# A change to a kernel

A Trainium2 kernel in raw Bass. Each change is traced through the code before it is run; then its result is given, and at the end why.

## The inputs

The reference program's inputs, by name, type and shape:

~~~text
x: float32 [32, 64, 256]
ctx_2048: float32 [32, 64, 256]
L0_xattn_Wh: float32 [2, 128, 128]
L0_xattn_wg_w: float32 [256, 256]
L0_xattn_wo_w: float32 [256, 256]
L0_xattn_gn_gamma: float32 [256]
L0_xattn_gn_beta: float32 [256]
L0_ffn_gate_w: float32 [16, 256]
L0_ffn_w_gate: float32 [16, 176, 256]
L0_ffn_w_up: float32 [16, 176, 256]
L0_ffn_w_down: float32 [16, 256, 176]
L1_ffn_gate_w: float32 [16, 256]
L1_ffn_expert_up_w: float32 [16, 352, 256]
L1_ffn_expert_down_w: float32 [16, 256, 176]
L1_ffn_shared_up_w: float32 [704, 256]
L1_ffn_shared_down_w: float32 [256, 352]
~~~

## The kernel

This version passes the check below. Parts that the changes do not touch are left out, as marked.

~~~python
from contextlib import ExitStack
import numpy as np
import concourse.bass as bass
from concourse import mybir
F32 = mybir.dt.float32
F32R = mybir.dt.float32r
BF16 = mybir.dt.bfloat16
ALU = mybir.AluOpType
ACT = mybir.ActivationFunctionType
AX = mybir.AxisListType.X
P = 128
B, S, D = 32, 64, 256
TOK = B * S
NT = TOK // P
DK = D // P
BLK = 512
NBLK = TOK // BLK
TPB = BLK // P
E = 16
HID = 176
SHARED = 352
EXPERT_SLABS = E * HID // P
NM = (EXPERT_SLABS, -(-(E * HID + SHARED) // P))
ROWS = 16
HALF = P // ROWS
HALF_SLABS = HID // ROWS
TOPK = (6, 4)
GROUPS, TOPG = 4, 2
HEADS, HD = 16, 16
RH = 2
PAIRS = HEADS // 2
HPH = HEADS // DK
SPREAD_ACT = 5
VW = 2 * (HD + 1)
WCOLS = 3 * DK * P
LN_EPS, GN_EPS = 1e-5, 1e-3
MASKED = -10000.0
RAW, UNROLL = 4, 4
PREP_STEPS = 13
STATS_FROM = 9
PREP_FROM = (8, 7)
PIECES = 2
def retention_mixture_layers(nc, x_d, ctxT_d, ctxV_d, wh_d, wg_d, wo_d, gamma_d, beta_d, router_d,
                             w0_d, w1_d, sel_d, identf_d, identb_d, dmask_d, dup_d, head_mask_d,
                             cbig_d, floor_d, out_d):
    w_d = (w0_d, w1_d)
    with ExitStack() as ctx:
        def sb(name, shape, dt=F32):
            return ctx.enter_context(nc.sbuf_tensor(name, shape, dt))
        def sem(name):
            return ctx.enter_context(nc.semaphore(name))
        x = sb("x", [P, NT, D])
        ident = sb("ident", [P, P])
        identb = sb("identb", [P, P], BF16)
        mean_var = sb("mean_var", [P, 4, NT, 2])
        var_eps = sb("var_eps", [P, 4, NT])
        rstd = sb("rstd", [P, 4, NT])
        minus_half = sb("minus_half", [P, NT])
        stats = sb("stats", [P, NT, 6])
        xn = sb("xn", [P, 2, 2, D])
        x_hi = sb("x_hi", [P, 2, DK, BLK], F32R)
        x_lo = sb("x_lo", [P, 2, DK, BLK], F32R)
# ... lines 63 to 72 left out
        def pair_of(at, width):
            return work[:, at:at + 2 * width].rearrange("p (s n) -> p s n", s=2)
        vt, gate, gate_g, gate_b, yn, wy, wyT = (pair_of(2 * D * n, D) for n in range(7))
        sg, sgc, h = (pair_of(2 * BLK * n, BLK) for n in range(3))
# ... lines 77 to 79 left out
        def until_values(width):
            free_at[0] += width
            return val_buf[:, free_at[0] - width:free_at[0]]
        wh = until_values(RH * P).rearrange("p (h n) -> p h n", h=RH)
        wg = until_values(DK * D).rearrange("p (k n) -> p k n", k=DK)
# ... lines 85 to 95 left out
        gn_rstd = sb("gn_rstd", [P, 2])
        head_mask = sb("head_mask", [P, HPH])
        cbig = sb("cbig", [P, BLK], BF16)
        floor = sb("floor", [P, S])
# ... lines 100 to 116 left out
        gmask = sb("gmask", [P, TPB, GROUPS])
        cw = sb("cw", [P, TPB, E])
        cwp = sb("cwp", [P, TPB, P], BF16)
        cwT = sb("cwT", [P, BLK], BF16)
        weights = sb("weights", [P, 2, E // HALF, BLK])
        one = sb("one", [P, BLK])
        w_raw = sb("w_raw", [P, RAW, WCOLS])
        sel = sb("sel", [P, E // HALF, P], BF16)
        w_hi = sb("w_hi", [P, 2, WCOLS], F32R)
        w_lo = sb("w_lo", [P, 2, WCOLS], F32R)
        h_hi = sb("h_hi", [P, 2, BLK], F32R)
        h_lo = sb("h_lo", [P, 2, BLK], F32R)
        psum = ctx.enter_context(nc.psum_tensor("psum", [P, 8, 512], F32))
        bank = [psum[:, i, :] for i in range(8)]
        prep_bank = bank[5]
        def tr_bank(ln, t):
            if ln == 0:
                return bank[t % 2][:, 0:D]
            if ln == 2:
                return bank[0][:, 0:D]
            return bank[0][:, D:2 * D] if (ln, t // TPB) == (3, 0) else prep_bank[:, 0:D]
        def sum_bank(b):
            return psum[:, 6:8, :] if b + 1 < NBLK else psum[:, 2:4, :]
        def logits_at(ln, j):
            at = bank[1] if (ln, j) == (3, 0) else prep_bank
            return at[:, PAIRS * VW:PAIRS * VW + TPB * E].rearrange("p (t e) -> p t e", t=TPB)
        def cwT_at(ln, j):
            if (ln, j) == (3, 0):
                return bank[0].bitcast(BF16)[:, BLK:2 * BLK]
            return prep_bank.bitcast(BF16)[:, 0:BLK]
        x_in = [sem(f"x_in{j}") for j in range(NBLK)]
        ident_in, consts_in, ctx_in, attw_in, vals_in = (sem(n) for n in ("ident_in", "consts_in", "ctx_in", "attw_in", "vals_in"))
        var_ready, rstd_ready, xn_ready, tr_done, tr_evac = (
            [sem(f"{n}{ln}") for ln in range(4)]
            for n in ("var_ready", "rstd_ready", "xn_ready", "tr_done", "tr_evac"))
        memset_done, tr_hi = sem("memset_done"), sem("tr_hi")
        q_done, k_done, q_evac, k_evac, ret_scores, ret_attn, ret_dup, ret_diag = (
            sem(n) for n in ("q_done", "k_done", "q_evac", "k_evac", "ret_scores", "ret_attn", "ret_dup", "ret_diag"))
        v_done, v_evac, g_done, g_relu, gates_ready, o_done, gn_var, gn_ready, wy_ready, wyT_done, wyT_evac, \
            proj_done, x_added = (sem(n) for n in (
                "v_done", "v_evac", "g_done", "g_relu", "gates_ready", "o_done", "gn_var", "gn_ready", "wy_ready",
                "wyT_done", "wyT_evac", "proj_done", "x_added"))
        router_split, logits_done, z_ready, ez_ready, cwp_ready, cwT_done, cwT_evac, weights_done, weights_ready = (
            sem(n) for n in ("router_split", "logits_done", "z_ready", "ez_ready", "cwp_ready", "cwT_done", "cwT_evac",
                             "weights_done", "weights_ready"))
        w_in = [sem(f"w_in{j}") for j in range(RAW)]
        up_hi, down_hi, up_split, down_split, gate_done, up_done, down_done = (
            sem(n) for n in ("up_hi", "down_hi", "up_split", "down_split", "gate_done", "up_done", "down_done"))
        silu_ready, sgc_ready, h_ready, h_hi_ready, h_lo_ready, y_evac, yT_done, y_added = (
            sem(n) for n in ("silu_ready", "sgc_ready", "h_ready", "h_hi_ready", "h_lo_ready", "y_evac",
                             "yT_done", "y_added"))
        keys_act, keys_pool, vals_clear, vals_ready, s_done, s_evac, smax_ready, shifted, probs_ready, pT_done, \
            pT_evac, pv_done, att_added = (sem(n) for n in (
                "keys_act", "keys_pool", "vals_clear", "vals_ready", "s_done", "s_evac", "smax_ready", "shifted",
                "probs_ready", "pT_done", "pT_evac", "pv_done", "att_added"))
        dve_chain, pool_chain, out_done = sem("dve_chain"), sem("pool_chain"), sem("out_done")
        STEPS = NBLK * sum(NM)
        def blocks(layer):
            return [(b, layer * NBLK * NM[0] + b * NM[layer]) for b in range(NBLK)]
        def over_steps(eng, layer, first, step):
            turns = (EXPERT_SLABS - PREP_STEPS - 1) // UNROLL
            peel = EXPERT_SLABS - 1 - turns * UNROLL
            for m in range(peel):
                step(first + m, m, first + m)
            with eng.Fori(0, turns) as turn:
                for u in range(UNROLL):
                    m = turn * UNROLL + (peel + u)
                    step(m + first, m, first + peel + u)
            for m in range(EXPERT_SLABS - 1, NM[layer]):
                step(first + m, m, first + m)
        def piece_of(k):
            n = B // (PIECES * NBLK)
            return slice(n * k, n * (k + 1))
        def keys_of(t, head):
            return keys[:, t % 2, :, :, head], ctxT[:, :, P * t:P * (t + 1)].rearrange("p g (b s) -> p g b s", b=2)
        def preparation(layer, b, m):
            return (2 * layer + 1, b + 1) if isinstance(m, int) and m < PREP_STEPS and b + 1 < NBLK else None
        def at_least(eng, semaphore, value):
            if not isinstance(value, int) or value > 0:
                eng.wait_ge(semaphore, value)
        block = ctx.enter_context(nc.Block())
        @block.sync
        def _(sp):
            sp.dma_start(ident[:], identf_d).then_inc(ident_in, 16)
            for j in range(NBLK):
                sp.dma_start(x[:, TPB * j:TPB * (j + 1), :],
                             x_d[BLK * j:BLK * (j + 1), :].rearrange("(t p) d -> p t d", p=P)).then_inc(x_in[j], 16)
            sp.dma_start(wh, wh_d).then_inc(attw_in, 16)
            sp.dma_start(ctxT[:], ctxT_d).then_inc(ctx_in, 16)
            for dst, src in ((wg, wg_d), (wo, wo_d), (gamma, gamma_d), (beta, beta_d),
                             (dmask, dmask_d), (dup, dup_d)):
                sp.dma_start(dst, src).then_inc(attw_in, 16)
            for dst, src in ((identb[:], identb_d), (sel[:], sel_d), (router[:], router_d), (head_mask[:], head_mask_d), (cbig[:], cbig_d),
                             (floor[:], floor_d)):
                sp.dma_start(dst, src).then_inc(consts_in, 16)
            sp.dma_start(ctxV[:].rearrange("p b i d -> p (b i d)"), ctxV_d).then_inc(vals_in, 16)
            def store(b):
                sp.wait_ge(y_added, NBLK + b + 1)
                sp.dma_start(out_d[BLK * b:BLK * (b + 1), :].rearrange("(t p) d -> p t d", p=P),
                             x[:, TPB * b:TPB * (b + 1), :]).then_inc(out_done, 16)
            def load(n, m, s):
                at_least(sp, down_split, n - (RAW - 1))
                sp.dma_start(w_raw[:, s % RAW, :], w_of[m]).then_inc(w_in[s % RAW], 16)
            for layer in range(2):
                w_of = w_d[layer]
                for b, first in blocks(layer):
                    over_steps(sp, layer, first, load)
                    if layer == 1 and b > 0:
                        store(b - 1)
            store(NBLK - 1)
            sp.wait_ge(out_done, 16 * NBLK)
        @block.gpsimd
        def _(pool):
            count = [0]
            def chain(ins):
                count[0] += 1
                ins.then_inc(pool_chain, 1)
                pool.wait_ge(pool_chain, count[0])
            def norm_scale(ln, j):
                t = slice(TPB * j, TPB * (j + 1))
                pool.wait_ge(var_ready[ln], j + 1)
                chain(pool.tensor_scalar(var_eps[:, ln, t], mean_var[:, ln, t, 1], LN_EPS, None, ALU.add))
                pool.tensor_tensor(rstd[:, ln, t], var_eps[:, ln, t], minus_half[:, t], ALU.pow).then_inc(rstd_ready[ln], 1)
            chain(pool.memset(minus_half[:], -0.5))
            pool.memset(attn_diag, 0.0).then_inc(memset_done, 1)
# ... lines 242 to 250 left out
            for t in range(NT):
                p = t % 2
                if t in (PREP_FROM[0], PREP_FROM[0] + TPB):
                    norm_scale(1, (t - PREP_FROM[0]) // TPB)
                pool.wait_ge(g_relu, t + 1)
                at_least(pool, wy_ready, t - 1)
# ... lines 257 to 262 left out
            def split_up(n, s):
                q, r, up = s % 2, s % RAW, slice(0, 2 * DK * P)
                pool.wait_ge(up_hi, n + 1)
                pool.tensor_tensor(w_lo[:, q, up], w_raw[:, r, up], w_hi[:, q, up], ALU.subtract) \
                    .then_inc(up_split, 1)
            def split_down(n, s):
                q, r, down = s % 2, s % RAW, slice(2 * DK * P, WCOLS)
                pool.wait_ge(down_hi, n + 1)
                pool.tensor_tensor(w_lo[:, q, down], w_raw[:, r, down], w_hi[:, q, down], ALU.subtract) \
                    .then_inc(down_split, 1)
            def values_piece(b, k):
                a, piece = k % 2, PIECES * b + k // 2
                rows, at, seqs = slice(S * a, S * (a + 1)), a * (HD + 1), piece_of(piece)
                pool.wait_ge(vals_clear, piece + 1)
                pool.wait_ge(vals_in, 16)
                pool.tensor_copy(vals[rows, seqs, :, at:at + HD], ctxV[rows, seqs]).then_inc(vals_ready, 1)
                pool.wait_ge(vals_ready, 2 * PIECES * b + k + 1)
            split_up(0, 0)
            for layer in range(2):
                for b, first in blocks(layer):
                    def step(n, m, s):
                        if not (isinstance(n, int) and n == STEPS - 1):
                            split_up(n + 1, s + 1)
                        split_down(n, s)
                        if isinstance(m, int) and m == EXPERT_SLABS - 1 and b + 2 < NBLK:
                            norm_scale(2 * layer + 1, b + 2)
                        if layer == 0 and isinstance(m, int) and 9 <= m < 9 + 2 * PIECES:
                            pool.wait_ge(down_split, n + 1)
                            values_piece(b, m - 9)
                    over_steps(pool, layer, first, step)
                if layer == 0:
                    def spread(t):
                        at_least(pool, s_done, t - 1)
                        for head in range(SPREAD_ACT, HPH):
                            dst, src = keys_of(t, head)
                            mask = head_mask[:, head:head + 1].unsqueeze(2).unsqueeze(3).broadcast_to([P, DK, 2, S])
                            last = pool.tensor_tensor(dst, src, mask, ALU.mult)
                        last.then_inc(keys_pool, 1)
                    norm_scale(2, 0)
                    spread(0)
                    for t in range(NT):
                        if t + 1 < NT:
                            spread(t + 1)
                        if t % TPB == 0 and t // TPB + 1 < NBLK:
                            norm_scale(2, t // TPB + 1)
                        if t in (PREP_FROM[1], PREP_FROM[1] + TPB):
                            norm_scale(3, (t - PREP_FROM[1]) // TPB)
                        pool.wait_ge(smax_ready, t + 1)
                        sc = probs[:, t % 2].rearrange("p (h k) -> p h k", h=HEADS)
# ... lines 312 to 314 left out
        def _(act):
            def high(ln, t):
                act.wait_ge(tr_done[ln], t + 1)
                cols = slice(P * (t % TPB), P * (t % TPB + 1))
                act.copy(x_hi[:, t // TPB % 2, :, cols],
                         tr_bank(ln, t).rearrange("p (k n) -> p k n", k=DK)).then_inc(tr_hi, 1)
            def router_exp(ln, j):
                act.wait_ge(z_ready, NBLK * (ln // 2) + j + 1)
                act.activation(ez[:], z[:], ACT.Exp).then_inc(ez_ready, 1)
            def combine_weights(ln, j):
                act.wait_ge(cwT_done, NBLK * (ln // 2) + j + 1)
                at_least(act, weights_done, NBLK * (ln // 2) + j)
                act.copy(cwT[:], cwT_at(ln, j)).then_inc(cwT_evac, 1)
            def spread_weights(ln, j):
                act.wait_ge(weights_done, NBLK * (ln // 2) + j + 1)
                act.copy(weights[:, j % 2], psum[:, 4:6, :]).then_inc(weights_ready, 1)
            def prepare(ln, j, m):
                if 1 <= m < 1 + TPB:
                    high(ln, TPB * j + m - 1)
                if m == 5:
                    router_exp(ln, j)
                if m == 11:
                    combine_weights(ln, j)
                if m == 12:
                    spread_weights(ln, j)
            def prepare_rest(ln):
                for m in range(11, PREP_STEPS):
                    prepare(ln, 0, m)
            def up_high(n, s):
                q, r, up = s % 2, s % RAW, slice(0, 2 * DK * P)
                act.wait_ge(w_in[r], (n - r) * (16 // RAW) + 16)
                at_least(act, up_done, n - 1)
                act.copy(w_hi[:, q, up], w_raw[:, r, up]).then_inc(up_hi, 1)
            for t in range(NT):
                act.wait_ge(tr_done[0], t + 1)
                act.copy(xT[:, :, P * t:P * (t + 1)],
                         tr_bank(0, t).rearrange("p (k n) -> p k n", k=DK)).then_inc(tr_evac[0], 1)
            for n in range(RH * NBLK):
                hd, j = n // NBLK, n % NBLK
                act.wait_ge(q_done, n + 1)
                act.copy(qT[:, hd, BLK * j:BLK * (j + 1)], bank[2 + n % 2]).then_inc(q_evac, 1)
            for i in range(NT + 3):
                if i < NT:
                    act.wait_ge(v_done, i + 1)
                    at_least(act, o_done, i - 1)
                    act.copy(vt[:, i % 2], bank[3][:, 0:D]).then_inc(v_evac, 1)
                    act.wait_ge(g_done, i + 1)
                    at_least(act, gates_ready, i - 1)
                    act.activation(gate[:, i % 2], bank[2][:, 0:D], ACT.Relu).then_inc(g_relu, 1)
                if i >= 3:
                    j = i - 3
                    act.wait_ge(wyT_done, j + 1)
                    at_least(act, proj_done, j - 1)
                    act.copy(wyT[:, j % 2], bank[4][:, 0:D]).then_inc(wyT_evac, 1)
                if PREP_FROM[0] < i:
                    prepare(1, 0, i - PREP_FROM[0] - 1)
                if i == NT // 2:
                    up_high(0, 0)
            def mixture(layer):
                def sum_to_sbuf(b, through):
                    act.wait_ge(down_done, through)
                    at_least(act, yT_done, NBLK * layer + b)
                    act.copy(ysb, psum[:, 6:8, :]).then_inc(y_evac, 1)
                for b, first in blocks(layer):
                    def step(n, m, s):
                        q, r, down = s % 2, s % RAW, slice(2 * DK * P, WCOLS)
                        if isinstance(m, int) and m == 1 and b > 0:
                            sum_to_sbuf(b - 1, first)
                        if not (isinstance(n, int) and n == STEPS - 1):
                            up_high(n + 1, s + 1)
                        act.wait_ge(gate_done, n + 1)
                        at_least(act, sgc_ready, n - 1)
                        act.activation(sg[:, q], bank[q], ACT.Silu).then_inc(silu_ready, 1)
                        at_least(act, down_done, n - 1)
                        act.copy(w_hi[:, q, down], w_raw[:, r, down]).then_inc(down_hi, 1)
                        if preparation(layer, b, m) and m != 5:
                            prepare(*preparation(layer, b, m), m)
                        act.wait_ge(h_ready, n + 1)
                        act.copy(h_hi[:, q], h[:, q]).then_inc(h_hi_ready, 1)
                        if preparation(layer, b, m) and m == 5:
                            prepare(*preparation(layer, b, m), m)
                    over_steps(act, layer, first, step)
                sum_to_sbuf(NBLK - 1, first + NM[layer])
            prepare_rest(1)
            mixture(0)
            act.wait_ge(yT_done, NBLK)
            def queries(t):
                act.wait_ge(tr_done[2], t + 1)
                at_least(act, s_done, t - 1)
                act.copy(q_t[:, t % 2], tr_bank(2, t).rearrange("p (k n) -> p k n", k=DK)).then_inc(tr_evac[2], 1)
            def spread(t):
                at_least(act, s_done, t - 1)
                for head in range(SPREAD_ACT):
                    dst, src = keys_of(t, head)
                    last = act.activation(dst, src, ACT.Copy, scale=head_mask[:, head:head + 1])
                last.then_inc(keys_act, 1)
            spread(0)
            queries(0)
            for i in range(NT + 2):
                if i >= 2:
                    j = i - 2
                    act.wait_ge(pT_done, j + 1)
                    at_least(act, pv_done, j - 1)
                    act.copy(probsT[:, j % 2], psum[:, 2:4, :].rearrange("p k n -> p (k n)")).then_inc(pT_evac, 1)
                if i + 1 < NT:
                    spread(i + 1)
                    queries(i + 1)
                if 1 <= i <= NT:
                    act.wait_ge(shifted, i)
                    act.activation(probs[:, (i - 1) % 2], probs[:, (i - 1) % 2], ACT.Exp).then_inc(probs_ready, 1)
                if PREP_FROM[1] <= i:
                    prepare(3, 0, i - PREP_FROM[1])
            prepare_rest(3)
            mixture(1)
        @block.vector
        def _(dve):
            count = [0]
            def chain(ins):
                count[0] += 1
                ins.then_inc(dve_chain, 1)
                dve.wait_ge(dve_chain, count[0])
            def norm_stats(ln, j):
                for t in range(TPB * j, TPB * (j + 1)):
                    last = dve.bn_stats(stats[:, t, :], x[:, t, :])
                chain(last)
                for t in range(TPB * j, TPB * (j + 1)):
                    last = dve.bn_aggr(mean_var[:, ln, t, :], stats[:, t, :])
                last.then_inc(var_ready[ln], 1)
            def tile_stats(ln, t):
                chain(dve.bn_stats(stats[:, t, :], x[:, t, :]))
                last = dve.bn_aggr(mean_var[:, ln, t, :], stats[:, t, :])
                if t % TPB == TPB - 1:
                    last.then_inc(var_ready[ln], 1)
            def normalise(ln, t):
                if t % TPB == 0:
                    dve.wait_ge(rstd_ready[ln], t // TPB + 1)
                at_least(dve, tr_done[ln], t - 1)
                dve.tensor_scalar(xn[:, ln % 2, t % 2], x[:, t, :], mean_var[:, ln, t, 0:1], rstd[:, ln, t:t + 1],
                                  ALU.subtract, ALU.mult).then_inc(xn_ready[ln], 1)
            def split_routers():
                chain(dve.tensor_copy(router_hi[:], router[:]))
                dve.tensor_tensor(router_lo[:], router[:], router_hi[:], ALU.subtract).then_inc(router_split, 1)
            def low(ln, t):
                dve.wait_ge(tr_hi, NT * (ln // 2) + t + 1)
                part, cols = t // TPB % 2, slice(P * (t % TPB), P * (t % TPB + 1))
                dve.tensor_tensor(x_lo[:, part, :, cols], tr_bank(ln, t).rearrange("p (k n) -> p k n", k=DK),
                                  x_hi[:, part, :, cols].bitcast(F32), ALU.subtract).then_inc(tr_evac[ln], 1)
            def over(a, n=E):
                return a.unsqueeze(2).broadcast_to([P, TPB, n])
            def router_shift(ln, j):
                dve.wait_ge(logits_done, NBLK * (ln // 2) + j + 1)
                chain(dve.tensor_reduce(zmax[:], logits_at(ln, j), AX, ALU.max))
                dve.tensor_tensor(z[:], logits_at(ln, j), over(zmax[:]), ALU.subtract).then_inc(z_ready, 1)
            scores = cand[:, :, 0:E]
            def router_softmax(ln, j):
                layer = ln // 2
                dve.wait_ge(ez_ready, NBLK * layer + j + 1)
                chain(dve.tensor_reduce(zsum[:], ez[:], AX, ALU.add))
                chain(dve.reciprocal(zrec[:], zsum[:]))
                chain(dve.tensor_tensor(scores, ez[:], over(zrec[:]), ALU.mult))
# ... lines 475 to 490 left out
            def router_choose(ln, j):
                layer = ln // 2
                width = E + 8 - TOPK[layer]
                for t in range(TPB):
                    last = dve.max(top[:, t, :], cand[:, t, 0:width])
                chain(last)
                for t in range(TPB):
                    last = dve.match_replace(left[:, t, 0:width], top[:, t, :], cand[:, t, 0:width], 0.0)
                chain(last)
                chain(dve.tensor_tensor(cw[:], scores, left[:, :, 0:E], ALU.subtract))
            def router_norm(ln, j):
                if ln // 2 == 1:
                    chain(dve.tensor_reduce(zsum[:], cw[:], AX, ALU.add))
                    chain(dve.tensor_scalar(zsum[:], zsum[:], 1e-20, None, ALU.add))
                    chain(dve.reciprocal(zrec[:], zsum[:]))
                    chain(dve.tensor_tensor(cw[:], cw[:], over(zrec[:]), ALU.mult))
            def router_parts(ln, j):
                at_least(dve, cwT_done, NBLK * (ln // 2) + j)
                parts = [cwp[:, :, E * k:E * (k + 1)] for k in range(3)]
                chain(dve.tensor_copy(parts[0], cw[:]))
                chain(dve.tensor_tensor(z[:], cw[:], parts[0], ALU.subtract))
                chain(dve.tensor_copy(parts[1], z[:]))
                dve.tensor_tensor(parts[2], z[:], parts[1], ALU.subtract).then_inc(cwp_ready, 1)
            router_stages = (router_softmax, router_groups, router_choose, router_norm, router_parts)
            def prepare(ln, j, m):
                if 1 <= m < 1 + TPB:
                    low(ln, TPB * j + m - 1)
                if m < TPB:
                    normalise(ln, TPB * j + m)
                if m == 5:
                    router_shift(ln, j)
                for at, stage in enumerate(router_stages):
                    if m == 6 + at:
                        stage(ln, j)
# ... lines 525 to 550 left out
            for i in range(NT + 3):
# ... lines 552 to 557 left out
                    dve.wait_ge(gates_ready, j + 1)
                    at_least(dve, wyT_done, j - 1)
                    chain(dve.tensor_tensor(wy[:, p], yn[:, p], gate_g[:, p], ALU.mult))
                    dve.tensor_tensor(wy[:, p], wy[:, p], gate_b[:, p], ALU.add).then_inc(wy_ready, 1)
                if i < NT:
                    p = i % 2
                    dve.wait_ge(o_done, i + 1)
                    chain(dve.bn_stats(gn_stats[:, p, :], bank[p][:, 0:D]))
                    at_least(dve, gn_ready, i - 1)
                    dve.bn_aggr(gn_mv[:, p, :], gn_stats[:, p, :]).then_inc(gn_var, 1)
                if i >= 3:
                    j = i - 3
                    dve.wait_ge(proj_done, j + 1)
                    dve.tensor_tensor(x[:, j, :], x[:, j, :], bank[6 + j % 2][:, 0:D], ALU.add).then_inc(x_added, 1)
                if PREP_FROM[0] - TPB <= i < PREP_FROM[0] + TPB:
                    dve.wait_ge(x_added, i - 3)
                    tile_stats(1, i - (PREP_FROM[0] - TPB))
                if PREP_FROM[0] <= i:
                    prepare(1, 0, i - PREP_FROM[0])
            def clear_values(piece):
                seqs = piece_of(piece)
                chain(dve.memset(vals[:, seqs], 0.0))
                for a in range(2):
                    rows, at = slice(S * a, S * (a + 1)), a * (HD + 1) + HD
                    last = dve.memset(vals[rows, seqs, :, at:at + 1], 1.0)
                last.then_inc(vals_clear, 1)
            def mixture(layer):
                def weight_of(b, m):
                    if not isinstance(m, int):
                        return weights[:, b % 2, 1]
                    return weights[:, b % 2, m // HALF_SLABS] if m < EXPERT_SLABS else one[:]
                def add_sum(b):
                    dve.wait_ge(yT_done, NBLK * layer + b + 1)
                    xs = x[:, TPB * b:TPB * (b + 1), :].rearrange("p (k t) d -> p k (t d)", k=2)
                    dve.tensor_tensor(xs, xs, sum_bank(b), ALU.add).then_inc(y_added, 1)
                for b, first in blocks(layer):
                    def step(n, m, s):
                        q = s % 2
                        if isinstance(m, int) and m == 1 and b > 0:
                            add_sum(b - 1)
                        dve.wait_ge(silu_ready, n + 1)
                        if isinstance(m, int) and m == 0:
                            dve.wait_ge(weights_ready, NBLK * layer + b + 1)
                        dve.tensor_tensor(sgc[:, q], sg[:, q], weight_of(b, m), ALU.mult).then_inc(sgc_ready, 1)
                        dve.wait_ge(up_done, n + 1)
                        dve.wait_ge(sgc_ready, n + 1)
                        dve.tensor_tensor(h[:, q], sgc[:, q], bank[2 + q], ALU.mult).then_inc(h_ready, 1)
                        if preparation(layer, b, m):
                            prepare(*preparation(layer, b, m), m)
                        if isinstance(m, int) and 0 <= m - STATS_FROM < TPB and b + 2 < NBLK:
                            tile_stats(2 * layer + 1, TPB * (b + 2) + m - STATS_FROM)
                        if layer == 0 and isinstance(m, int) and m in (7, 9):
                            clear_values(PIECES * b + (m - 7) // 2)
                        dve.wait_ge(h_hi_ready, n + 1)
                        at_least(dve, down_done, n - 1)
                        dve.tensor_tensor(h_lo[:, q], h[:, q], h_hi[:, q].bitcast(F32), ALU.subtract) \
                           .then_inc(h_lo_ready, 1)
                    over_steps(dve, layer, first, step)
                if layer == 0:
                    norm_stats(2, 0)
                    for t in range(2):
                        normalise(2, t)
                add_sum(NBLK - 1)
                dve.wait_ge(y_added, NBLK * (layer + 1))
            mixture(0)
            def heads(t):
                return probs[:, t % 2].rearrange("p (h k) -> p h k", h=HEADS)
            for i in range(NT + 2):
                if i < NT:
                    if i % TPB == 0 and i // TPB + 1 < NBLK:
                        norm_stats(2, i // TPB + 1)
                    if i + 2 < NT:
                        normalise(2, i + 2)
                    dve.wait_ge(s_done, i + 1)
                    at_least(dve, pT_done, i - 1)
                    src = psum[:, 4 + 2 * (i % 2):6 + 2 * (i % 2), :].rearrange("p k (h s) -> p (k h) s", s=S)
                    dve.scalar_tensor_tensor(out=heads(i), in0=src, scalar=HD ** -0.5,
                                             in1=floor[:].unsqueeze(1).broadcast_to([P, HEADS, S]),
                                             op0=ALU.mult, op1=ALU.max).then_inc(s_evac, 1)
                    dve.wait_ge(s_evac, i + 1)
                    dve.tensor_reduce(smax[:, i % 2], heads(i), AX, ALU.max).then_inc(smax_ready, 1)
                if i >= 2:
                    j = i - 2
                    dve.wait_ge(pv_done, j + 1)
                    o = bank[1][:, 0:PAIRS * VW].rearrange("p (h w) -> p h w", w=HD + 1)
                    chain(dve.reciprocal(orec[:, j % 2], o[:, :, HD]))
                    chain(dve.tensor_tensor(onorm[:, j % 2].rearrange("p (h d) -> p h d", d=HD), o[:, :, 0:HD],
                                            orec[:, j % 2].unsqueeze(2).broadcast_to([P, HEADS, HD]), ALU.mult))
                    dve.tensor_tensor(x[:, j, :], x[:, j, :], onorm[:, j % 2], ALU.add).then_inc(att_added, 1)
                if PREP_FROM[1] - TPB <= i < PREP_FROM[1] + TPB:
                    dve.wait_ge(att_added, i - 2)
                    tile_stats(3, i - (PREP_FROM[1] - TPB))
                if PREP_FROM[1] <= i:
                    prepare(3, 0, i - PREP_FROM[1])
            dve.wait_ge(att_added, NT)
            mixture(1)
        @block.tensor
        def _(pe):
            def transposes(ln, t):
                pe.wait_ge(xn_ready[ln], t + 1)
                if ln % 2 == 1 and t % TPB == 0:
                    at_least(pe, weights_ready, NBLK * (ln // 2) + t // TPB)
                at_least(pe, tr_evac[ln], t if ln else t - 1)
                for k in range(DK):
                    last = pe.transpose(tr_bank(ln, t)[:, P * k:P * (k + 1)],
                                        xn[:, ln % 2, t % 2, P * k:P * (k + 1)], ident[:])
                last.then_inc(tr_done[ln], 1)
            def three(out, a, b, start, stop):
                pe.matmul(out, a[0], b[0], start=start, stop=False)
                pe.matmul(out, a[0], b[1], start=False, stop=False)
                return pe.matmul(out, a[1], b[0], start=False, stop=stop)
            def logits(ln, t):
                layer, j, i = ln // 2, t // TPB, t % TPB
                pe.wait_ge(tr_evac[ln], t + 1)
                tile = slice(P * i, P * (i + 1))
                for k in range(DK):
                    e = slice((layer * DK + k) * E, (layer * DK + k + 1) * E)
                    last = three(logits_at(ln, j)[:, i, :], (x_hi[:, j % 2, k, tile], x_lo[:, j % 2, k, tile]),
                                 (router_hi[:, e], router_lo[:, e]), k == 0, k == DK - 1)
                if i == TPB - 1:
                    last.then_inc(logits_done, 1)
            def combine_weights(ln, j):
                pe.wait_ge(cwp_ready, NBLK * (ln // 2) + j + 1)
                for t in range(TPB):
                    last = pe.transpose(cwT_at(ln, j)[:, P * t:P * (t + 1)], cwp[:, t, :], identb[:])
                last.then_inc(cwT_done, 1)
            def spread_weights(ln, j):
                pe.wait_ge(cwT_evac, NBLK * (ln // 2) + j + 1)
                for g in range(E // HALF):
                    last = pe.matmul(bank[4 + g], sel[:, g, :], cwT[:], start=True, stop=True)
                last.then_inc(weights_done, 1)
            def prepare(ln, j, m):
                if 2 <= m < 2 + TPB:
                    logits(ln, TPB * j + m - 2)
                if 1 <= m < 1 + TPB:
                    transposes(ln, TPB * j + m - 1)
                if m == 11:
                    combine_weights(ln, j)
                if m == 12:
                    spread_weights(ln, j)
            def prepare_rest(ln, begin):
                for m in range(begin, PREP_STEPS):
                    prepare(ln, 0, m)
            pe.wait_ge(ident_in, 16)
# ... lines 702 to 704 left out
            pe.wait_ge(ctx_in, 16)
            pe.wait_ge(tr_evac[0], NT)
            for n in range(RH * NBLK):
                hd, cols = n // NBLK, slice(BLK * (n % NBLK), BLK * (n % NBLK + 1))
# ... lines 709 to 722 left out
            for i in range(NT + 4):
# ... lines 724 to 732 left out
                if i < NT:
                    p, tile = i % 2, slice(P * i, P * (i + 1))
                    for hd in range(RH):
                        last = pe.matmul(bank[3][:, P * hd:P * (hd + 1)], ctxT[:, hd, tile], wh[:, hd, :],
                                         start=True, stop=True)
                    last.then_inc(v_done, 1)
                    at_least(pe, g_relu, i)
                    for k in range(DK):
                        last = pe.matmul(bank[2][:, 0:D], xT[:, k, tile], wg[:, k, :], start=k == 0,
                                         stop=k == DK - 1)
                    last.then_inc(g_done, 1)
                if 3 <= i < NT + 3:
# ... lines 745 to 747 left out
                    for k in range(DK):
                        last = pe.transpose(bank[4][:, P * k:P * (k + 1)], wy[:, p, P * k:P * (k + 1)], ident[:])
                    last.then_inc(wyT_done, 1)
                if 4 <= i:
                    p = (i - 4) % 2
                    pe.wait_ge(wyT_evac, i - 3)
                    at_least(pe, x_added, i - 5)
                    for k in range(DK):
                        last = pe.matmul(bank[6 + p][:, 0:D], wyT[:, p, P * k:P * (k + 1)], wo[:, k, :],
                                         start=k == 0, stop=k == DK - 1)
                    last.then_inc(proj_done, 1)
                if PREP_FROM[0] < i:
                    prepare(1, 0, i - PREP_FROM[0] - 1)
            def mixture(layer):
                def sum_transposed(b):
                    pe.wait_ge(y_evac, NBLK * layer + b + 1)
                    for t in range(TPB):
                        for k in range(DK):
                            at = D * (t % 2) + P * k
                            last = pe.transpose(sum_bank(b)[:, t // 2, at:at + P], ysb[:, k, P * t:P * (t + 1)], ident[:])
                    last.then_inc(yT_done, 1)
                for b, first in blocks(layer):
                    def up(n, m, s):
                        q, r = s % 2, s % RAW
                        pe.wait_ge(up_split, n + 1)
                        def half(out, base):
                            for k in range(DK):
                                w = slice(base + P * k, base + P * (k + 1))
                                last = three(out, (w_hi[:, q, w], w_lo[:, q, w]),
                                             (x_hi[:, b % 2, k], x_lo[:, b % 2, k]), k == 0, k == DK - 1)
                            return last
                        at_least(pe, silu_ready, n - 1)
                        half(bank[q], 0).then_inc(gate_done, 1)
                        if isinstance(m, int) and m == 1 and b > 0:
                            sum_transposed(b - 1)
                        if preparation(layer, b, m):
                            prepare(*preparation(layer, b, m), m)
                        at_least(pe, h_ready, n - 1)
                        half(bank[2 + q], DK * P).then_inc(up_done, 1)
                    def down(n, s, start, stop):
                        q = s % 2
                        pe.wait_ge(down_split, n + 1)
                        pe.wait_ge(h_lo_ready, n + 1)
                        for k in range(DK):
                            w = slice(2 * DK * P + P * k, 2 * DK * P + P * (k + 1))
                            last = three(bank[6 + k], (w_hi[:, q, w], w_lo[:, q, w]), (h_hi[:, q], h_lo[:, q]),
                                         start, stop)
                        last.then_inc(down_done, 1)
                    def step(n, m, s):
                        up(n, m, s)
                        if isinstance(m, int) and m == 1:
                            at_least(pe, y_added, NBLK * layer + b)
                        if not isinstance(m, int) or m > 0:
                            down(n - 1, s - 1, isinstance(m, int) and m == 1, False)
                        elif b > 0:
                            down(n - 1, s - 1, False, True)
                    over_steps(pe, layer, first, step)
                down(first + NM[layer] - 1, first + NM[layer] - 1, False, True)
                sum_transposed(NBLK - 1)
            prepare_rest(1, PREP_STEPS - 2)
            mixture(0)
            transposes(2, 0)
            for i in range(NT + 2):
                if i < NT:
                    p = i % 2
                    pe.wait_ge(keys_act, i + 1)
                    pe.wait_ge(keys_pool, i + 1)
                    pe.wait_ge(tr_evac[2], i + 1)
                    at_least(pe, s_evac, i - 1)
                    for g in range(DK):
                        out = bank[4 + 2 * p + g]
                        pe.matmul(out, identb[:], cbig[:], start=True, stop=False, skip_group_check=True)
                        for b in range(2):
                            q = slice(S * b, S * (b + 1))
                            last = pe.matmul(out[q], q_t[:, p, g, q],
                                             keys[:, p, g, b].rearrange("p h s -> p (h s)"), start=False, stop=True,
                                             skip_group_check=True)
                    last.then_inc(s_done, 1)
                at_least(pe, tr_evac[3], min(i - PREP_FROM[1] - 1, TPB))
                if i + 1 < NT:
                    transposes(2, i + 1)
                if 2 <= i - PREP_FROM[1] < 2 + TPB:
                    pe.wait_ge(att_added, i - 2)
                    logits(3, i - PREP_FROM[1] - 2)
                if i >= 2:
                    j = i - 2
                    p = j % 2
                    pe.wait_ge(vals_ready, 2 * PIECES * NBLK)
                    pe.wait_ge(pT_evac, j + 1)
                    at_least(pe, att_added, j)
                    if i > PREP_FROM[1] + 5:
                        pe.wait_ge(z_ready, NBLK + 1)
                    for b in range(2):
# ... lines 841 to 844 left out
                    last.then_inc(pv_done, 1)
                if 1 <= i - PREP_FROM[1] < 1 + TPB:
                    pe.wait_ge(tr_evac[2], min(i + 2, NT))
                    transposes(3, i - PREP_FROM[1] - 1)
                if 1 <= i <= NT:
                    j = i - 1
# ... lines 851 to 853 left out
                    for n in range(PAIRS):
                        last = pe.transpose(bank[2 + n // 4][:, P * (n % 4):P * (n % 4 + 1)],
                                            probs[:, p, P * n:P * (n + 1)], ident[:])
                    last.then_inc(pT_done, 1)
            prepare_rest(3, PREP_STEPS - 2)
            mixture(1)
def masks():
# ... lines 861 to 868 left out
    chan = np.arange(P)
    head_mask = np.stack([(chan // HD == h) for h in range(HPH)], 1).astype(f)
    sel = np.zeros((P, E // HALF, P), f)
    for k in range(3):
# ... lines 873 to 875 left out
    masked = np.tile(masked, (2, HPH))
    return {
        "identf": np.eye(P, dtype=f), "identb": np.eye(P, dtype=f), "dmask": dmask, "dup": np.hstack([eye, eye]),
        "head_mask": head_mask, "sel": sel, "cbig": np.where(masked, f(-2.0 ** 100), f(0.0)).astype(f),
        "floor": np.where(masked[:, 0:S], f(MASKED), f(-3.4e38)).astype(f),
    }
def by_slab(w):
    return w.reshape(E // HALF, HALF, HALF_SLABS, ROWS, D).transpose(0, 2, 1, 3, 4).reshape(E * HID, D)
def slabs(gate, up, down):
    n = gate.shape[0] // P
    parts = [w.reshape(n, P, DK, P).transpose(0, 3, 2, 1).reshape(n, P, DK * P) for w in (gate, up)]
    return np.ascontiguousarray(np.concatenate(parts + [down.reshape(n, P, D)], 2))
def kernel(**inputs):
    import concourse.bacc as bacc
# ... lines 890 to 920 left out
    aps = [nc.dram_tensor(k, v.shape, mybir.dt.from_np(v.dtype), kind="ExternalInput").ap()
           for k, v in arrays.items()]
    out = nc.dram_tensor("out", (TOK, D), F32, kind="ExternalOutput").ap()
# ... lines 924 to 927 left out
~~~

## The check

Each version is built for the chip and then run in the instruction-level simulator with its race detector on. The run must end, and the outputs must be finite and agree with the reference within bounds. A version can fail by a data race, a semaphore race, a deadlock, NaN or inf, wrong values, a read of memory that it has not written, or a refusal by the build. The simulator fills memory that was never written with NaN and refuses most reads of bytes that still belong to an earlier tile.

## Change 1, to the kernel above

~~~diff
--- before.py
+++ after.py
@@ -38,7 +38,7 @@
 RAW, UNROLL = 4, 4
 PREP_STEPS = 13
 STATS_FROM = 9
-PREP_FROM = (8, 7)
+PREP_FROM = (7, 6)
 PIECES = 2
 def retention_mixture_layers(nc, x_d, ctxT_d, ctxV_d, wh_d, wg_d, wo_d, gamma_d, beta_d, router_d,
                              w0_d, w1_d, sel_d, identf_d, identb_d, dmask_d, dup_d, head_mask_d,
@@ -129,9 +129,11 @@
         psum = ctx.enter_context(nc.psum_tensor("psum", [P, 8, 512], F32))
         bank = [psum[:, i, :] for i in range(8)]
         prep_bank = bank[5]
+        def xn_of(ln, t):
+            return xn[:, t // 2 % 2 if ln == 0 else ln % 2, t % 2]
         def tr_bank(ln, t):
             if ln == 0:
-                return bank[t % 2][:, 0:D]
+                return bank[t % 4][:, 0:D]
             if ln == 2:
                 return bank[0][:, 0:D]
             return bank[0][:, D:2 * D] if (ln, t // TPB) == (3, 0) else prep_bank[:, 0:D]
@@ -337,8 +339,8 @@
                     combine_weights(ln, j)
                 if m == 12:
                     spread_weights(ln, j)
-            def prepare_rest(ln):
-                for m in range(11, PREP_STEPS):
+            def prepare_rest(ln, begin):
+                for m in range(begin, PREP_STEPS):
                     prepare(ln, 0, m)
             def up_high(n, s):
                 q, r, up = s % 2, s % RAW, slice(0, 2 * DK * P)
@@ -370,6 +372,12 @@
                     prepare(1, 0, i - PREP_FROM[0] - 1)
                 if i == NT // 2:
                     up_high(0, 0)
+            def spread(t):
+                at_least(act, s_done, t - 1)
+                for head in range(SPREAD_ACT):
+                    dst, src = keys_of(t, head)
+                    last = act.activation(dst, src, ACT.Copy, scale=head_mask[:, head:head + 1])
+                last.then_inc(keys_act, 1)
             def mixture(layer):
                 def sum_to_sbuf(b, through):
                     act.wait_ge(down_done, through)
@@ -394,21 +402,15 @@
                         if preparation(layer, b, m) and m == 5:
                             prepare(*preparation(layer, b, m), m)
                     over_steps(act, layer, first, step)
+                if layer == 0:
+                    spread(0)
                 sum_to_sbuf(NBLK - 1, first + NM[layer])
-            prepare_rest(1)
+            prepare_rest(1, PREP_STEPS - 2)
             mixture(0)
-            act.wait_ge(yT_done, NBLK)
             def queries(t):
                 act.wait_ge(tr_done[2], t + 1)
                 at_least(act, s_done, t - 1)
                 act.copy(q_t[:, t % 2], tr_bank(2, t).rearrange("p (k n) -> p k n", k=DK)).then_inc(tr_evac[2], 1)
-            def spread(t):
-                at_least(act, s_done, t - 1)
-                for head in range(SPREAD_ACT):
-                    dst, src = keys_of(t, head)
-                    last = act.activation(dst, src, ACT.Copy, scale=head_mask[:, head:head + 1])
-                last.then_inc(keys_act, 1)
-            spread(0)
             queries(0)
             for i in range(NT + 2):
                 if i >= 2:
@@ -424,7 +426,7 @@
                     act.activation(probs[:, (i - 1) % 2], probs[:, (i - 1) % 2], ACT.Exp).then_inc(probs_ready, 1)
                 if PREP_FROM[1] <= i:
                     prepare(3, 0, i - PREP_FROM[1])
-            prepare_rest(3)
+            prepare_rest(3, PREP_STEPS - 1)
             mixture(1)
         @block.vector
         def _(dve):
@@ -448,8 +450,8 @@
             def normalise(ln, t):
                 if t % TPB == 0:
                     dve.wait_ge(rstd_ready[ln], t // TPB + 1)
-                at_least(dve, tr_done[ln], t - 1)
-                dve.tensor_scalar(xn[:, ln % 2, t % 2], x[:, t, :], mean_var[:, ln, t, 0:1], rstd[:, ln, t:t + 1],
+                at_least(dve, tr_done[ln], t - (1 if ln else 3))
+                dve.tensor_scalar(xn_of(ln, t), x[:, t, :], mean_var[:, ln, t, 0:1], rstd[:, ln, t:t + 1],
                                   ALU.subtract, ALU.mult).then_inc(xn_ready[ln], 1)
             def split_routers():
                 chain(dve.tensor_copy(router_hi[:], router[:]))
@@ -570,8 +572,9 @@
                     dve.wait_ge(proj_done, j + 1)
                     dve.tensor_tensor(x[:, j, :], x[:, j, :], bank[6 + j % 2][:, 0:D], ALU.add).then_inc(x_added, 1)
                 if PREP_FROM[0] - TPB <= i < PREP_FROM[0] + TPB:
-                    dve.wait_ge(x_added, i - 3)
-                    tile_stats(1, i - (PREP_FROM[0] - TPB))
+                    tile = i - (PREP_FROM[0] - TPB)
+                    dve.wait_ge(x_added, tile + 1)
+                    tile_stats(1, tile)
                 if PREP_FROM[0] <= i:
                     prepare(1, 0, i - PREP_FROM[0])
             def clear_values(piece):
@@ -645,8 +648,9 @@
                                             orec[:, j % 2].unsqueeze(2).broadcast_to([P, HEADS, HD]), ALU.mult))
                     dve.tensor_tensor(x[:, j, :], x[:, j, :], onorm[:, j % 2], ALU.add).then_inc(att_added, 1)
                 if PREP_FROM[1] - TPB <= i < PREP_FROM[1] + TPB:
-                    dve.wait_ge(att_added, i - 2)
-                    tile_stats(3, i - (PREP_FROM[1] - TPB))
+                    tile = i - (PREP_FROM[1] - TPB)
+                    dve.wait_ge(att_added, tile + 1)
+                    tile_stats(3, tile)
                 if PREP_FROM[1] <= i:
                     prepare(3, 0, i - PREP_FROM[1])
             dve.wait_ge(att_added, NT)
@@ -657,10 +661,10 @@
                 pe.wait_ge(xn_ready[ln], t + 1)
                 if ln % 2 == 1 and t % TPB == 0:
                     at_least(pe, weights_ready, NBLK * (ln // 2) + t // TPB)
-                at_least(pe, tr_evac[ln], t if ln else t - 1)
+                at_least(pe, tr_evac[ln], t if ln else t - 3)
                 for k in range(DK):
                     last = pe.transpose(tr_bank(ln, t)[:, P * k:P * (k + 1)],
-                                        xn[:, ln % 2, t % 2, P * k:P * (k + 1)], ident[:])
+                                        xn_of(ln, t)[:, P * k:P * (k + 1)], ident[:])
                 last.then_inc(tr_done[ln], 1)
             def three(out, a, b, start, stop):
                 pe.matmul(out, a[0], b[0], start=start, stop=False)
@@ -804,7 +808,7 @@
                     over_steps(pe, layer, first, step)
                 down(first + NM[layer] - 1, first + NM[layer] - 1, False, True)
                 sum_transposed(NBLK - 1)
-            prepare_rest(1, PREP_STEPS - 2)
+            prepare_rest(1, PREP_STEPS - 1)
             mixture(0)
             transposes(2, 0)
             for i in range(NT + 2):
~~~

### Trace

1. Hunks in order.
- `PREP_FROM` becomes (7, 6). It moves early preparation for ln 1 and ln 3 on all engines, and the Pool `norm_scale` trips.
- `xn_of`: ln 0 gets four xn slots, using both halves. `tr_bank(0, t)` becomes `bank[t % 4]`.
- ACT `prepare_rest` takes `begin`.
- ACT `spread` is defined earlier. `spread(0)` runs inside `mixture(0)`, before the last `sum_to_sbuf`, and `act.wait_ge(yT_done, NBLK)` goes.
- ACT rest starts at 11 for ln 1 and 12 for ln 3.
- `normalise` and `transposes` for ln 0 wait at distance 3.
- DVE stats waits are rewritten as `tile + 1`.
- PE rest for ln 1 starts at 12.

2. ln 0 ring on xn. Slot (t//2%2, t%2) gives 00, 01, 10, 11, then tile 4 returns to 00. Normalise of tile 4 waits `tr_done[0]` at 1, so the tile 0 transposes have read the slot. Tile 15 waits 12, covering tile 11. The ring is exact. The subscript parses as (conditional, t % 2), giving a [P, D] view, and the writer and the PE reader use the same function.

3. ln 0 ring on PSUM. Tile 4 returns to bank 0 and waits `tr_evac[0]` at 1; tile 15 waits 12. Do banks 2 and 3 have another user here? The q evacuation reads `bank[2 + n % 2]`, and `pe.wait_ge(tr_evac[0], NT)` stands before that PE loop. PE lines 702 to 704 are left out; the printed wait follows them.

4. Who protects xn[:, 1] when ln 1 starts? `normalise(1, 0)` at DVE i=7 has no positive `tr_done[1]` wait. The slot was last read by `transposes(0, 14)`. By i=7 DVE has waited `proj_done` at 5, an increment on a later PE matmul. The Trainium skill's TensorE page says matmuls start and complete in program order. `normalise(2, 0)` on xn[:, 0] is later still.

5. Retention, statistics. DVE covers i=3..10, tile = i-3. At i=3, the add of j=0 raises `x_added` to 1 and the wait is 1. At i=10, j=7 gives 8 and the wait is 8. So each same-engine read of x follows a completion wait. Var block 0 is raised at i=6 and block 1 at i=10; Pool asks at t=7 and t=11. Could Pool starve that? DVE i=6 needs `proj_done` 4 from PE i=7, whose `at_least(pe, g_relu, i)` asks 7. ACT i=6 asks `gates_ready` 5, given by Pool t=4. There is no cycle in the printed lines; DVE lines 552 to 557, Pool 257 to 262 and PE 724 to 732 are left out in part.

6. Retention, preparation. DVE m=i-7, ACT and PE m=i-8. At DVE i=8, `low(1,0)` wants `tr_hi` 1 from ACT i=9, after PE i=9 transposes. ACT i=9 asks `gates_ready` 8 (Pool t=7) and `wyT_done` 7 (PE i=9). PE i=9 asks `x_added` 4 and `xn_ready[1]` 1 (DVE i=7). All are earlier. Middle trip: DVE i=12, m=5 wants `logits_done` 1 from PE i=13 (m=5), which wants `tr_evac[1]` 4 from DVE i=11.

7. Last trips and coverage. DVE reaches i=18, m=11, beyond stage m=10 at i=17. ACT reaches i=18, m=10, and the rest runs 11, 12. PE reaches i=19, m=11, and the rest runs 12. Each m runs once. PE's `combine_weights(1,0)` at i=19 wants `cwp_ready` 1 from DVE i=17, which needs `proj_done` 15 from PE i=18. DVE i=18 needs projection 15, issued in PE i=19 before the preparation. No cycle. Bank 5 then has no pending reader: `cwp_ready` follows z, and z follows the logits reads. `spread_weights` writes banks 4 and 5 after `cwT_evac`; bank 4's last wyT was evacuated under `wyT_evac` 16.

8. Attention, statistics. DVE i=2..9, tile=i-2. At i=2, j=0 gives `att_added` 1, wait 1; at i=9, 8 and 8. Var block 0 comes at i=5 and block 1 at i=9; Pool t=6 and t=10 ask. Does `norm_stats(2, ·)` collide on `stats`? It writes tiles 4-7, 8-11, 12-15 at i=0, 4, 8. `tile_stats(3)` is on tile 2 at i=4 and tile 6 at i=8. No overlap at those times.

9. Attention, bank 0. At PE i=7: `tr_evac[2]` 9 before `transposes(3,0)`, given by ACT i=7 `queries(8)`, which stands before ACT's preparation. At i=8 PE waits `tr_evac[3]` at min(1,4)=1 before `transposes(2,9)` touches bank 0, so DVE `low` has finished. At i=11 the wait is 4. ACT `high(3,0)` at i=7, m=1 and DVE `low(3,0)` at i=7 follow in turn.

10. Attention, bank 1. Logits run at PE i=8..11, each waiting `att_added` i-2; at i=8 that is 6, meaning output 5, written by PE i=7, has been read. At i=11 tile 3 closes `logits_done` 5. DVE i=11 first waits `pv_done` 10 and then reads the logits; that pv is finished. PE i=12 satisfies `i > PREP_FROM[1] + 5` (12 > 11) and waits `z_ready` 5. The pv `start` flags clear bits, not data, per the Trainium skill's PSUM page, so the logits survive.

11. Attention end. ACT i=11 exp waits z from DVE i=11; DVE i=12 softmax waits that exp. ACT i=17 now does m=11 inside the loop, waiting `cwT_done` 5. PE issues it after its loop; does PE i=17 need ACT beyond this point? It asks `pT_evac` 16, which ACT i=17 gives first. `cwp_ready` 5 comes from DVE i=16. ACT rest does 12, PE rest 11 and 12. Complete.

12. Early `spread(0)`. It has no positive wait. Sources `ctxT` and `head_mask`: ACT has waited on `weights_done`, while PE waited `ctx_in`; the exact `consts_in` wait is unseen, but PE used `sel` from that group. Destination `keys`, slot 0: no PE score has read it. Its allocation is in left-out lines. If it overlaid sg or sgc, those reads finished before the `h_ready` ACT already took. A span as large as ysb would also meet Pool's heads 5 to 7, which run without waiting for yT. An overlay on h would leave DVE's last `h_lo` read open; no printed line shows one.

13. Dropped `yT_done` wait. `queries(0)` waits `tr_done[2]` 1, issued by PE after `sum_transposed(3)`. By the printed lines, ysb is next written under its own name in layer 1 under `at_least(act, yT_done, 4)`. `sum_to_sbuf(3)` still waits for `down_done`; spread feeds nothing that PE needs first, so no cycle.

14. Weighing. Rings, counts and m-coverage all close. The riskiest new access is ACT's keys write while the last `h_lo` and down projection run. The last ACT `h_ready` wait closes sg and sgc, and a separate keys store would close the rest. The forecast is a pass, with that hidden allocation as the remaining doubt.

Verdict before the run: it passes the check (chance of passing: 83 in 100).

### Result

The version failed with a data race.

~~~text
PsumBankConflict: PSUM bank conflict (core 0): PE WRITE(psum) and the earlier DVE READ(psum) both use PSUM bank 1, partitions 0-31, and nothing orders them: the earlier instruction is DVE instruction #774 and engine PE is only synchronized with DVE instructions through #772.
Prior Instruction I-5832 : DVE TensorTensor wait:S[dve_chain]>=181 out=[dt.float32@onorm_set+256:[[512, 128], [1, 256]]] in=[dt.float32@psum_set+512:[[4096, 128], [17, 16], [1, 16]], dt.float32@orec_set+16:[[32, 128], [1, 16], [0, 16]]] op=AluOpType.mult  update:S[dve_chain]++1
Current Instruction I-10059 :  PE Matmult wait:S[silu_ready]>=88 out=[dt.float32@psum_set+512:[[4096, 128], [1, 512]]] in=[dt.float32r@x_hi_set:[[2048, 128], [1, 512]], dt.float32r@w_hi_set+768:[[1536, 128], [1, 128]]] start_tensor_calc=True stop_tensor_calc=False tile_size=(128, 128) tile_position=(0, 0) 
~~~

## Trying a fix

DVE #774 multiplies `o` in bank 1 into `onorm` slot 1: output 15, DVE i=17. PE's write is the first gate matmul of n=89: `silu_ready` 88 is n-1 and q=1. With `PREP_FROM[1]` at 6, `router_parts` (m=10) ends DVE i=16, so its `cwp_ready` increment is #772, directly before the reciprocal #773 and #774. At 7 it ended i=17, behind both reads. PE's last `att_added` wait is 15, for output 14; `silu_ready` 88 dates from layer 0. Step 11 counts the trips but omits this read. PE needs `att_added` at NT, raised after #774, before layer 1. Between the rest of the preparation, which writes banks 0, 4 and 5, and `mixture(1)` is late enough. In retention, projection 15 is read before `h_lo_ready` 1, which `down(0)` awaits, so no twin there.

~~~diff
--- before.py
+++ after.py
@@ -861,4 +861,5 @@
                     last.then_inc(pT_done, 1)
             prepare_rest(3, PREP_STEPS - 2)
+            pe.wait_ge(att_added, NT)
             mixture(1)
 def masks():
~~~

`att_added` reaches 16 once the add behind #774 completes, so every layer 1 gate write follows both reads of bank 1. No cycle arises: that add needs only `pv_done` 16, which PE i=17 issues before the wait, and 16 is the final count. `gate_done` also carries the order to ACT's first layer 1 writes. The remaining doubt is an overlap in left-out allocations during layer 1; the run had already passed layer 0 and the early `spread(0)`. Chance of passing: 90 in 100.

The patched version passed the check.

The pass confirms that `att_added` at NT closes the race; this version was not run on a chip. The order comes one step earlier than bank 1 needs, so step 88's gate matmuls in bank 0 give up their overlap with the last attention reads. The forecast's "ACT's first layer 1 writes" is wrong: `up_high(n + 1, s + 1)` stands before the `gate_done` wait, which covers the `sg` writes.

## Why change 1 failed

The rule comes from the message and the Trainium skill's PSUM page: a VectorE read and a TensorE write of one bank and quadrant must be ordered. Before the change, `cwp_ready` 5 in `combine_weights(3, 0)` did that by its place behind the last reads. On a chip an overlap raises `PSUM_COLLISION` and can return wrong data. The PE work in between does not order the two accesses.

The trace in hindsight. Step 11 went wrong. It wrote "`cwp_ready` 5 comes from DVE i=16" and ended "Complete", having checked that each m runs and that PE i=17 is not blocked. It did not ask what the increment's old place had covered.

The printed code showed it: in the DVE loop the `if i >= 2` reads stand before `prepare(3, 0, i - PREP_FROM[1])`, and DVE has one more trip after i = 16. Following PE past `prepare_rest(3, PREP_STEPS - 2)` to m = 1, where `at_least(pe, silu_ready, n - 1)` is met by a layer 0 count, would have exposed bank 1.

Step 10 examined bank 1 for logits and pv, but not for its next writer in `mixture(1)`. Step 7 did look for pending readers at the retention seam, but only of banks 5 and 4; the same question at the attention seam, put to each bank, finds the fault. Step 14 summed up that "Rings, counts and m-coverage all close", which left the seam out, and put the risk on the keys write, where the runs show no fault.

To carry over. When a constant moves a pipelined stage to an earlier trip, take each semaphore that the other engine waits on from it and list the reads and writes that now fall after the increment. Follow each to the next conflicting access on another engine, by bank and quadrant in PSUM and by bytes elsewhere, and check that some other wait still orders the two.
